# A change to a kernel

A Trainium2 kernel in raw Bass. Each change is traced through the code before it is run; then its result is given, and at the end why.

## The inputs

From the reference program:

~~~python
kernel_name = 'mk_gnn_resnorm_d1_gnn_r8_4d5555'
~~~

The reference program's inputs, by name, type and shape:

~~~text
x: float32 [12500, 128]
src: int32 [200000]
dst: int32 [200000]
edge_type_9: int32 [200000]
L0_gnn_W_msg: float32 [128, 128]
L0_gnn_b_msg: float32 [128]
L0_gnn_edge_embed: float32 [9, 128]
L0_gnn_W_ih: float32 [384, 128]
L0_gnn_W_hh: float32 [384, 128]
L0_gnn_b_ih: float32 [384]
L0_gnn_b_hh: float32 [384]
~~~

## The kernel

This version passes the check below. Parts that the changes do not touch are left out, as marked.

~~~python
import math
import concourse.bass as bass
from concourse import mybir
from contextlib import ExitStack
N, H, E, NT = 12500, 128, 200000, 9
P = 128
G = 4
TILES = 1564
ND = 3584
BN = 256
FB = 128
NQ = ND // FB
CB0 = ND // BN
MOST = 5
HI = 98
HC = HI + 1
TAIL = N - (HI - 1) * P
SPREAD = math.sqrt(E * math.sqrt(ND / N) * (1 - math.sqrt(ND / N)))
T0 = int((E * math.sqrt(ND / N) - 4.5 * SPREAD) // (G * P)) * G
TC = int((E * math.sqrt(ND / N) + 4.5 * SPREAD) // P) + 2
NG = TILES - T0
GROUPS = NG // G
EP = TILES * P
W = 96
NB = 3
RING = 23
KB = 4
OB = 8
ROUNDS = TILES // RING
GP = 256
R = 7 * BN
NBLK = (N + BN - 1) // BN
ACC = N + 100
DUMP = N
EPS = 1e-5
MARGIN = 100.0
PARTS = 8
XU = 4
UNITS = -(-HI // XU)
PRE = 9
PER = 2
LEAD = 4
REST = 4
AHEAD = 3
SWITCH = 22
FIRST = 8
STEPS = (3, 4)
SHIFT = 3
XS = 3 * HI * H // 2
BW = HC * FB // 2
F32 = mybir.dt.float32
BF16 = mybir.dt.bfloat16
F16 = mybir.dt.float16
I32 = mybir.dt.int32
U16 = mybir.dt.uint16
ALU = mybir.AluOpType
ACT = mybir.ActivationFunctionType
AX = mybir.AxisListType.X
ET = mybir.EngineType
def place(rank):
    return N * (rank / E) ** 2
def width(g):
    r = min(E, T0 * P + 512 * (g + 1))
    nodes = 512 * 2.0 * N * r / (E * E)
    return min(W, 4 * math.ceil((nodes + 7.0 * math.sqrt(512.0) * nodes / 512 + 4) / 4))
def tiles_for(n, m):
    mean = E * (math.sqrt((n + m) / N) - math.sqrt(n / N))
    return math.ceil((mean + 5.5 * math.sqrt(mean) + 1) / P)
def dense_windows():
    out, n = [], 0
    while n < ND:
        m = max([1] + [k for k in range(2, MOST + 1) if n % FB + k <= FB and tiles_for(n, k) == 1])
        out.append((n, m, tiles_for(n, m)))
        n += m
    return out
def dense_slots():
    slots, banks, held = [], [], MOST
    for n, m, tiles in dense_windows():
        if held + m > MOST or n % FB == 0:
            banks.append([n, 0, None])
            held = 0
        for k in range(tiles):
            slots.append((n, m, k, tiles, len(banks) - 1, held))
        held += m
        banks[-1][1:] = [held, len(slots) - 1]
    return slots, banks
DS, BANKS = dense_slots()
SLOTS_N = len(DS)
J = -(-SLOTS_N // P)
LAST_BANK = [max(i for i, bk in enumerate(BANKS) if bk[0] // FB == q) for q in range(NQ)]
FIRST_BANK = [min(i for i, bk in enumerate(BANKS) if bk[0] // FB == q) for q in range(NQ)]
def slot_table():
    thr = [float(n) for n, *_ in DS] + [0.0] * (J * P - SLOTS_N)
    off = [float(P * k) for _, _, k, *_ in DS] + [0.0] * (J * P - SLOTS_N)
    end = [float(n + m) if k == t - 1 else -1.0 for n, m, k, t, *_ in DS] + [-1.0] * (J * P - SLOTS_N)
    return [[t[j * P + p] for t in (thr, off, end) for j in range(J)] for p in range(P)]
STAGES = ("hh", "ms", "ih", "rz", "t2", "th", "yt", "turn", "bn", "sd", "ln")
SLOTS = (("hh", "ms"), ("ih", "rz"), (), ("t2", "th", "zero"), ("yt",), (), ("turn",), ("bn", "sd"), ("ln",))
def dense_units():
    units = []
    for q in range(NQ + 1):
        own = [("B", i) for i, d in enumerate(DS) if d[0] // FB == q]
        parts = [("F", q - 1, f) for f in range(PARTS)] if q else []
        dve = sum(0.33 + 0.026 * DS[u[1]][1] for u in own)
        pe = sum(0.04 + 0.0415 * DS[u[1]][1] for u in own) + 2.05 * len(parts)
        mixed = sorted([((k + 0.5) / len(own), u) for k, u in enumerate(own)] +
                       [((k + 0.5) / PARTS, u) for k, u in enumerate(parts)])
        span = max(dve / 0.67, pe / 0.70)
# ... lines 109 to 118 left out
    def pick(g, top):
        if first and added >= 2 * (first[0] + 1):
            return first.pop(0)
        if main and (g >= GROUPS or top - MARGIN >= BN * (main[0] + 1)):
            return main.pop(0)
        return None
    def step(g, top):
        nonlocal done, low, clear
        out = []
        for a in list(active):
            slot = a.pop(0)
            for it in slot:
                if it[0] == "zero":
                    clear = max(clear, BN * (it[2] + 1) + R)
            out += slot
            if not a:
                active.remove(a)
        if late is None:
            free = not active
        else:
            free = len(active) < 2 and (not active or len(SLOTS) - len(active[-1]) >= SHIFT - 1)
        b = pick(g, top) if free else None
        if b is not None:
            slots = [[(s, done, b) for s in slot if s != "zero" or b >= CB0] for slot in SLOTS]
            if b >= CB0:
                low = BN * (b + 1)
                if b > CB0 and (BN * b - ND) % R == 0:
                    slots[0].insert(0, ("wrap", b))
            done += 1
            active.append(slots)
        return out
# ... lines 150 to 182 left out
    while active or first or main:
        items += step(GROUPS, N)
    return items, lb, ub, late
TN = 4 * -(-J // 4)
ITEMS, LB, UB, LATE = schedule()
WG = [width(g) for g in range(GROUPS)]
ORDER = [it[2] for it in ITEMS if it[0] == "hh"]
POS = {b: i for i, b in enumerate(ORDER)}
def updates_before():
    n, start, out = 0, 0, {}
    for it in ITEMS:
        if it[0] in ("G", "end"):
            start = n
        if it[0] == "hh":
            out[("sums", it[1])] = start
        out[it] = n
        if it[0] == "wrap":
            start = n + 2
        n += {"GA": 1, "zero": 1, "wrap": 2}.get(it[0], 0)
    return out
BEFORE = updates_before()
def wing(i, slow):
    return 0 if slow or i < LATE else (i - LATE + 1) % 2
def before(i, slow):
    j = i - 1
    while j >= 0 and wing(j, slow) != wing(i, slow):
        j -= 1
    return j + 1
def gnn_kernel(nc, x, xT, srcT, dstT, typT, dstG, dstC, dstS, dstB, rec, srcA, typA, dstE, low, table,
               wmT, bmsg, emb, wihT, whhT, bih, bhh, out):
    ctx = ExitStack()
    with ctx:
        def sb(name, shape, dt=F32):
            return ctx.enter_context(nc.sbuf_tensor(name, shape, dt))
        def pb(name, shape):
            return ctx.enter_context(nc.psum_tensor(name, shape, F32))
        def sem(name):
            return ctx.enter_context(nc.semaphore(name))
        mem = sb("mem", [P, XS + 2 * (R + W) + 2 * BW])
        xs = mem[:, 0:XS].bitcast(BF16).rearrange("p (h c f) -> p h c f", c=3, h=HI)
        ring = mem[:, XS:XS + 2 * (R + W)].rearrange("p (a n) -> p a n", a=2)
        bw = [mem[:, XS + 2 * (R + W) + k * BW:XS + 2 * (R + W) + (k + 1) * BW] for k in range(2)]
        Bb = [b.bitcast(F16).rearrange("p (h d) -> p h d", h=HC) for b in bw]
# ... lines 226 to 228 left out
        slow_tI = bw[1][:, TILES:2 * TILES].bitcast(I32)
        slow_typ = bw[1][:, 2 * TILES:2 * TILES + TILES // 2].bitcast(F16)
        at = [0]
        def early(n):
            at[0] += n
            assert at[0] <= BW
            return bw[0][:, at[0] - n:at[0]]
        gI = early(2 * G * P).bitcast(I32).rearrange("p (j e) -> p j e", j=2)
        dstI = early(NG).bitcast(I32)
        typI = early(NG).bitcast(I32)
# ... lines 239 to 242 left out
        pre = bw[0][:, 0:2 * J * P].bitcast(F16).rearrange("p (c j e) -> p c j e", c=4, j=J)
        hiI = bw[0][:, 2 * J * P:3 * J * P].bitcast(I32).rearrange("p (j e) -> p j e", j=J)
        idx = sb("idx", [P, NG], I32)
        rel = sb("rel", [P, GROUPS, G], F16)
        typ = sb("typ", [P, NG], F16)
        prm = sb("prm", [P, 4, J * P], F16)
        lo, key, typd, dre = (prm[:, c, :] for c in range(4))
        words = prm[:, :, :].rearrange("p c n -> p (c n)").bitcast(F32)
        fineI = words[:, 0:J * P].bitcast(I32).rearrange("p (j e) -> p j e", j=J)
        fine = words[:, J * P:2 * J * P].rearrange("p (j e) -> p j e", j=J)
        tab = sb("tab", [P, 3, J])
        thr, off, end = (tab[:, k, :] for k in range(3))
        cnt1 = sb("cnt1", [P, J])
# ... lines 256 to 263 left out
        iota = sb("iota", [P, MOST * HC], F16)
# ... lines 265 to 267 left out
        pid = sb("pid", [P, P], BF16)
        xg = sb("xg", [P, RING, 3 * H], BF16)
        ohs = sb("ohs", [P, AHEAD, G * W])
        lbF = ohs[0:1, :, :].rearrange("p a w -> p (a w)")[:, 0:3 * GROUPS]
        tohb = sb("tohb", [P, AHEAD, G, NT], BF16)
        ohk = sb("ohk", [P, KB, MOST * HC + 1], BF16)
        junk = ohk[:, :, :].rearrange("p k n -> p (k n)")
        chk = junk[0:1, 0:6 * GROUPS].bitcast(F32)
        ohl = sb("ohl", [P, KB, P], BF16)
        ohd = sb("ohd", [P, 2, OB, MOST], BF16)
        tohd = sb("tohd", [P, 2, OB, NT], BF16)
        tohs = sb("tohs", [P, NT])
        spare = sb("spare", [P, 1])
        mm = sb("mm", [P, 2, 2])
        den = sb("den", [P, 2, 2, BN])
        wm = sb("wm", [P, H])
        em = sb("em", [NT, H])
        bmb = sb("bmb", [NT, H])
# ... lines 286 to 303 left out
        x_d = nc.dram_tensor("x_split", (N, 3 * H), BF16, kind="Internal").ap()
        g_d = nc.dram_tensor("g_scratch", (2 * GP,), F32, kind="Internal").ap()
        psb = pb("psb", [P, NB, 512])
        psf = pb("psf", [P, 512])
# ... lines 308 to 319 left out
        S = {n: sem(n) for n in names}
# ... lines 321 to 324 left out
        def xg32(slot):
            return xg[:, slot, 0:2 * H].bitcast(F32)
        def onehots(g):
            w = WG[g]
            f = ohs[:, g % AHEAD, 0:G * w]
            halves = f.bitcast(BF16).rearrange("p (g w k) -> p g w k", g=G, k=2)
            return f.rearrange("p (g w) -> p g w", g=G), halves[:, :, :, 1]
        def unit(u):
            return u * XU, min((u + 1) * XU, HI)
        def size(b):
            n = min(BN, N - b * BN)
            return b * BN, n, n // 2
        def read_flag(engine):
            return nc.values_load(flag[0:1, 0:1], engines=[engine], min_val=0, max_val=100,
                                  skip_runtime_bounds_check_because="a count of violated conditions")
        def store(sp, i):
            n0, n, q = size(ORDER[i])
            sp.wait_ge(S["s_ln"], i + 1)
            sp.dma_start(out[n0:n0 + n, :].rearrange("(p s) h -> p (s h)", s=2),
                         yo[0:q, i % 2, :, :].rearrange("p s h -> p (s h)")).then_inc(s_o[i % 2], 16)
# ... lines 345 to 353 left out
            def load_x(u):
                if u >= 4:
                    sp.wait_ge(S["s_p1"], u - 3)
                h0, h1 = unit(u)
                full = min(h1, HI - 1)
                sp.dma_start(x1[:, u % 4, 0:(full - h0) * H].rearrange("p (h f) -> p h f", f=H),
                             x[h0 * P:full * P, :].rearrange("(h p) f -> p h f", p=P)).then_inc(s_xd[u % 4], 16)
                if full < h1:
                    sp.dma_start(x1[0:TAIL, u % 4, (full - h0) * H:(h1 - h0) * H],
                                 x[full * P:N, :]).then_inc(s_xd[u % 4], 16)
# ... lines 364 to 373 left out
            def split_out(u):
                h0, h1 = unit(u)
                full = min(h1, HI - 1)
                sp.wait_ge(S["s_xl"], u + 1)
                sp.dma_start(x_d[h0 * P:full * P, :].rearrange("(h p) f -> p h f", p=P),
                             xs[:, h0:full, :, :].rearrange("p h c f -> p h (c f)")).then_inc(S["s_xw"], 16)
                if full < h1:
                    sp.dma_start(x_d[full * P:N, :],
                                 xs[0:TAIL, full, :, :].rearrange("p c f -> p (c f)")).then_inc(S["s_xw"], 16)
# ... lines 383 to 410 left out
            def gather(p, split, idx=idx):
                if p >= RING:
                    pool.wait_ge(S["s_used"], p - RING + 1)
                pool.indirect_dma_start(
                    out=xg[:, p % RING, :] if split else xg32(p % RING), out_offset=None, in_=x_d if split else x,
                    in_offset=bass.IndirectOffsetOnAxis(ap=idx[:, p:p + 1], axis=0),
                ).then_inc(s_g[p % RING], 16)
# ... lines 418 to 445 left out
        def _(v):
            cnt = [0]
            def link(ins):
                cnt[0] += 1
                ins.then_inc(S["s_d"], 1)
                v.wait_ge(S["s_d"], cnt[0])
            def more(ins):
                cnt[0] += 1
                ins.then_inc(S["s_d"], 1)
            def settle():
                v.wait_ge(S["s_d"], cnt[0])
# ... lines 457 to 472 left out
            v.tensor_reduce(mm[:, 0, :], gI, AX, ALU.min)
            v.tensor_reduce(mm[:, 1, :], gI, AX, ALU.max).then_inc(S["s_mg"], 1)
            more(v.memset(one[:, :], 1.0))
            v.wait_ge(S["s_fine"], 16 * J)
# ... lines 477 to 483 left out
            link(v.tensor_tensor(cnt2[:, :], cnt2[:, :], off, ALU.add))
            v.tensor_scalar(recP[:, :], cnt2[:, :], 3.0, None, ALU.mult).then_inc(S["s_ptr"], 1)
            more(v.memset(ring[:, :, :], 0.0))
            more(v.memset(psg[:, 0:2 * P], 0.0))
            more(v.memset(eps[:, :], EPS))
            v.wait_ge(S["s_so"], 16)
            link(v.tensor_tensor(junk[:, 0:TILES], sortI[:, 0:TILES], sortI[:, 1:TILES + 1], ALU.is_gt))
            link(v.tensor_reduce(badc[:, J:J + 1], junk[:, 0:TILES], AX, ALU.add))
            v.wait_ge(S["s_tl"], 16)
            more(v.tensor_copy(typ[:, :], typI))
            v.wait_ge(S["s_dt"], 16)
            v.wait_ge(S["s_bg"], 16)
            link(v.tensor_scalar(gm[:, 0, 0:GROUPS], gm[:, 0, 0:GROUPS], float(ND), None, ALU.max))
# ... lines 497 to 500 left out
            def part(t, k, n):
                return t[:, k * GROUPS:k * GROUPS + n]
# ... lines 503 to 514 left out
            link(v.tensor_reduce(vi[:, 4:5], vi[:, 0:4], AX, ALU.add))
            v.tensor_scalar(flag[:, :], vi[:, 4:5], 100.0, None, ALU.min).then_inc(S["s_fl"], 1)
            over = chk[:, 0:GROUPS]
            for _ in range((N - ND) // R):
# ... lines 519 to 528 left out
            def final(kind, i, b, slow, seen):
                n0, n, q = size(b)
                k = wing(i, slow)
                _, pB, pC = banks[k]
                r = rzs[k][:, :, 0:n]
                yT = yTs[k]
                o = (n0 - ND) % R
                t = tns[k][:, :, 0:n]
                xx = xb[:, i % 2, 0:n]
                if kind == "t2":
                    v.wait_ge(S["s_rz"], 2 * i + 2)
                    v.wait_ge(S["s_pg"], i + 1)
                    link(v.scalar_tensor_tensor(out=t[:, 0, :], in0=pB[:, 0:n], scalar=bh[:, 2:3],
                                                in1=r[:, 0, :], op0=ALU.add, op1=ALU.mult))
                    v.tensor_tensor(t[:, 1, :], t[:, 0, :], pB[:, BN:BN + n], ALU.add).then_inc(S["s_t2"], 1)
                elif kind == "yt":
                    v.wait_ge(S["s_n"], i + 1)
                    link(v.tensor_tensor(t[:, 0, :], xx, t[:, 2, :], ALU.subtract))
                    link(v.tensor_tensor(t[:, 0, :], t[:, 0, :], r[:, 1, :], ALU.mult))
                    v.wait_ge(S["s_pg"], i + 1)
                    v.scalar_tensor_tensor(out=yT[:, 0:n], in0=xx, scalar=2.0, in1=t[:, 0, :],
                                           op0=ALU.mult, op1=ALU.subtract).then_inc(S["s_y"], 1)
                elif kind == "bn":
                    v.wait_ge(S["s_pt"], i + 1)
                    for s in range(2):
                        more(v.bn_stats(st[0:q, s, :], pC[0:q, BN + s * H:BN + (s + 1) * H]))
                    for s in range(2):
                        v.wait_ge(S["s_d"], cnt[0] - 1 + s)
                        ins = v.bn_aggr(mv[0:q, s, :], st[0:q, s, :])
                    ins.then_inc(S["s_mv"], 1)
                elif kind == "ln":
                    v.wait_ge(S["s_sd"], i + 1)
                    if i >= 2:
                        v.wait_ge(s_o[i % 2], 16 * (i // 2))
                    link(v.reciprocal(rs[0:q, :], sd[0:q, :]))
                    for s in range(2):
                        ins = v.tensor_scalar(yo[0:q, i % 2, s, :], pC[0:q, BN + s * H:BN + (s + 1) * H],
                                              mv[0:q, s, 0:1], rs[0:q, s:s + 1], ALU.subtract, ALU.mult)
                    ins.then_inc(S["s_ln"], 1)
                    v.wait_ge(S["s_ln"], i + 1)
                elif kind == "zero":
                    v.wait_ge(S["s_pm"], i + 1)
                    v.wait_ge(S["s_acc"], seen)
                    v.memset(ring[:, :, o:o + n], 0.0).then_inc(S["s_acc"], 1)
            linked = cnt[0]
            with v.If(bad == 0):
                settle()
                regs = {}
                def prepare(it):
                    if it[0] == "G":
                        g = it[1]
                        b, w = g % AHEAD, WG[g]
                        if g >= AHEAD:
                            v.wait_ge(S["s_grp"], g - AHEAD + 1)
                        v.tensor_tensor(onehots(g)[0], rel[:, g, :].unsqueeze(2).to_broadcast([P, G, w]),
                                        iotaF[:, 0:w].unsqueeze(1).to_broadcast([P, G, w]), ALU.is_equal)
                        v.tensor_tensor(tohb[:, b, :, :],
                                        typ[:, g * G:g * G + G].unsqueeze(2).to_broadcast([P, G, NT]),
                                        iotaF[:, 0:NT].unsqueeze(1).to_broadcast([P, G, NT]),
                                        ALU.is_equal).then_inc(S["s_oh"], 1)
                    elif it[0] == "B":
                        e = it[1]
                        b, w = e % KB, DS[e][1] * HC
                        if e % (4 * P) == 0:
                            v.wait_ge(S["s_te"], 4 * (e // (4 * P) + 1))
                        if e >= KB:
                            v.wait_ge(S["s_kd"], e - KB + 1)
                        if e % OB == 0:
                            m = e // OB % 2
                            v.tensor_tensor(ohd[:, m, :, :], dre[:, e:e + OB].unsqueeze(2).to_broadcast([P, OB, MOST]),
                                            iota[:, 0:MOST].unsqueeze(1).to_broadcast([P, OB, MOST]), ALU.is_equal)
                            v.tensor_tensor(tohd[:, m, :, :], typd[:, e:e + OB].unsqueeze(2).to_broadcast([P, OB, NT]),
                                            iota[:, 0:NT].unsqueeze(1).to_broadcast([P, OB, NT]), ALU.is_equal)
                        v.tensor_scalar(ohl[:, b, :], iota[:, 0:P], lo[:, e:e + 1], None, ALU.is_equal)
                        v.tensor_scalar(ohk[:, b, 0:w], iota[:, 0:w], key[:, e:e + 1], None,
                                        ALU.is_equal).then_inc(S["s_ok"], 1)
                def dense_keys():
                    srcs, dsts, typs = (recI[:, :, :, c] for c in range(3))
                    more(v.tensor_scalar(hiI[:, :, :], srcs, 7, None, ALU.arith_shift_right))
                    more(v.tensor_tensor(pre[:, 3, :, :], dsts, thr.unsqueeze(2).to_broadcast([P, J, P]), ALU.subtract))
                    settle()
                    more(v.tensor_scalar(srcs, srcs, P - 1, None, ALU.bitwise_and))
                    more(v.tensor_scalar(pre[:, 3, :, :], pre[:, 3, :, :], float(MOST + 1), None, ALU.min))
                    settle()
                    v.tensor_copy(pre[:, 0, :, :], srcs)
                    v.scalar_tensor_tensor(out=pre[:, 1, :, :], in0=pre[:, 3, :, :], scalar=float(HC), in1=hiI[:, :, :],
                                           op0=ALU.mult, op1=ALU.add)
                    v.tensor_copy(pre[:, 2, :, :], typs).then_inc(S["s_prm"], 1)
                def load_bases(table, at, k, hi):
                    _, vals = nc.values_load_multi_w_load_instructions(
                        table[0:1, at:at + k], engines=[ET.DVE], min_val=0, max_val=hi,
                        skip_runtime_bounds_check_because="the least destination of a group is a node")
                    return vals
                def consume(it):
                    seen = BEFORE[it]
                    if it[0] == "GA":
# ... lines 625 to 631 left out
                        d = ring[:, :, bass.ds(regs[g], WG[g])]
                        v.tensor_tensor(d, d, g2[:, :, 0:WG[g]], ALU.add).then_inc(S["s_acc"], 1)
                    elif it[0] == "K":
                        dense_keys()
                    elif it[0] == "wrap":
                        v.wait_ge(S["s_acc"], seen)
                        m = ring[:, :, 0:W]
                        v.tensor_tensor(m, m, ring[:, :, R:R + W], ALU.add).then_inc(S["s_acc"], 1)
                        v.wait_ge(S["s_acc"], seen + 1)
                        v.memset(ring[:, :, R:R + W], 0.0).then_inc(S["s_acc"], 1)
                    elif it[0] in STAGES or it[0] == "zero":
                        final(*it, False, seen)
                ahead = {None: [("G", 0)]}
                for kind, back in (("G", AHEAD - 1), ("B", KB - 1)):
                    own = [it for it in ITEMS if it[0] == kind]
                    for a, it in enumerate(own):
                        if it != ("G", 0):
                            ahead.setdefault((own[a - back] if kind == "B" else ("GA", own[a - back][1])) if a >= back
# ... lines 650 to 656 left out
            with v.Else():
# ... lines 658 to 662 left out
                v.wait_ge(S["s_xl"], PRE - 2)
                link(v.memset(mem[:, 0:2 * ACC], 0.0))
                v.wait_ge(S["s_st"], 16)
                link(v.tensor_copy(slow_typ, slow_tI))
                v.drain().then_inc(S["s_sl"], 1)
                with v.Fori(0, ROUNDS) as i:
                    for s in range(RING):
                        t = i * RING + s
                        v.wait_ge(S["s_tr"], t + 1)
                        v.tensor_tensor(tohs[:, :], slow_typ[:, bass.ds(t, 1)].to_broadcast([P, NT]),
                                        iotaF[:, 0:NT], ALU.is_equal).then_inc(S["s_toh"], 1)
                        v.wait_ge(S["s_tr"], t + 2)
                        v.memset(spare[:, :], 0.0)
# ... lines 676 to 688 left out
        def _(pe):
            def split(t):
                if t < UNITS:
                    h0, h1 = unit(t)
                    m = (h1 - h0) * H
                    pe.wait_ge(s_xd[t % 4], 16 * (t // 4 + 1) + (16 if h1 == HI else 0))
                    if t >= 4:
                        pe.wait_ge(S["s_xl"], t - 3)
                    pe.matmul(xbank[t % 4][:, 0:m], ident[:, :], x1[:, t % 4, 0:m], start=True, stop=True,
                              skip_group_check=True)
                    pe.wait_ge(S["s_xc"], t + 1)
                    pe.matmul(xbank[t % 4][:, 0:m], nid[:, :], xs[:, h0:h1, 0, :], start=False,
                              stop=True, skip_group_check=True).then_inc(S["s_p1"], 1)
                if 1 <= t <= UNITS:
                    h0, h1 = unit(t - 1)
                    m = (h1 - h0) * H
                    pe.wait_ge(S["s_xe"], t)
                    pe.matmul(xbank[(t - 1) % 4][:, 0:m], nid[:, :], xs[:, h0:h1, 1, :], start=False,
                              stop=True, skip_group_check=True).then_inc(S["s_p2"], 1)
            pe.wait_ge(S["s_id"], 2)
            pe.wait_ge(S["s_nid"], 1)
# ... lines 710 to 712 left out
            pe.matmul(psb[0:1, 0, 0:J + 1], one[:, :], badc[:, :], start=True, stop=True,
                      skip_group_check=True).then_inc(S["s_sum"], 1)
            pe.wait_ge(S["s_fl"], 1)
            bad = read_flag(ET.PE)
            def final(kind, i, b, slow, seen):
                n0, n, q = size(b)
                xx = xb[:, i % 2, 0:n]
                w = wing(i, slow)
                p = before(i, slow)
                pA, pB, pC = banks[w]
                yT = yTs[w]
                if kind == "hh":
                    if slow:
                        pe.wait_ge(S["s_main"], 1)
                    elif b < CB0:
                        pe.wait_ge(S["s_cp"], 2 * b + 2)
                    else:
                        pe.wait_ge(S["s_acc"], seen)
                    o = (n0 - ND) % R
                    sums = whole[:, :, n0:n0 + n] if slow else \
                        den[:, b % 2, :, 0:n] if b < CB0 else ring[:, :, o:o + n]
                    if p:
                        pe.wait_ge(S["s_ln"], p)
                    if i == 0 and not slow:
                        pe.wait_ge(S["s_xl"], UNITS)
                    if w and p == 0:
                        pe.wait_ge(S["s_eb"], len(BANKS))
                    pe.matmul(pC[:, 0:n], wm[:, :], sums[:, 0, :], start=True, stop=False,
                              skip_group_check=True)
                    pe.matmul(pC[:, 0:n], em[:, :], sums[0:NT, 1, :], start=False, stop=True,
                              skip_group_check=True).then_inc(S["s_pm"], 1)
                    pe.wait_ge(s_x[i % 2], 16 * (i // 2 + 1))
                    if p:
                        pe.wait_ge(S["s_rz"], 2 * p)
                        pe.wait_ge(S["s_t2"], p)
                    for k, (bank, o) in enumerate(((pA, 0), (pA, BN), (pB, 0))):
                        pe.matmul(bank[:, o:o + n], whh[:, k * H:(k + 1) * H], xx, start=(o == 0),
                                  stop=(k == 2), skip_group_check=True)
                elif kind == "ih":
                    pe.wait_ge(S["s_ms"], i + 1)
                    for k, (bank, o) in enumerate(((pA, 0), (pA, BN), (pB, BN))):
                        ins = pe.matmul(bank[:, o:o + n], wih[:, k * H:(k + 1) * H], yT[:, 0:n], start=False,
                                        stop=True, skip_group_check=True)
                    ins.then_inc(S["s_pg"], 1)
                elif kind == "turn":
                    pe.wait_ge(S["s_y"], i + 1)
                    yv = yT[:, 0:n].rearrange("f (p s) -> f s p", s=2)
                    for s in range(2):
                        ins = pe.transpose(pC[0:q, BN + s * H:BN + (s + 1) * H], yv[:, s, :], ident[:, :])
                    ins.then_inc(S["s_pt"], 1)
            with pe.If(bad == 0):
                pe.wait_ge(S["s_id"], 2)
                for it in ITEMS:
                    if it[0] == "G":
# ... lines 767 to 772 left out
                        for j in range(G):
# ... lines 774 to 778 left out
                            else:
                                for c in range(3):
                                    ins = pe.matmul(g2[:, 0, 0:w], xg[:, p % RING, c * H:(c + 1) * H], oh16[:, j, :],
                                                    start=(j == 0 and c == 0), stop=(j == G - 1 and c == 2),
                                                    skip_group_check=True)
                            ins.then_inc(S["s_used"], 1)
                        for j in range(G):
                            ins = pe.matmul(g2[0:NT, 1, 0:w], tohb[:, g % AHEAD, j, :], oh16[:, j, :], start=False,
                                            stop=(j == G - 1), skip_group_check=True)
                        ins.then_inc(S["s_grp"], 1)
                    elif it[0] == "X":
                        split(it[1])
                    elif it[0] == "T":
                        i = it[1]
                        if i == 0:
                            pe.wait_ge(S["s_prm"], 1)
                        if i >= NB:
                            pe.wait_ge(S["s_te"], i - NB + 1)
                        js = range(i // 4 * 4, min(J, i // 4 * 4 + 4))
                        for j in js:
                            ins = pe.matmul(psb[:, i % NB, (j % 4) * P:(j % 4 + 1) * P], pre[:, i % 4, j, :], pid[:, :],
                                            start=True, stop=True, skip_group_check=True)
                        ins.then_inc(S["s_tm"], 1)
                    elif it[0] == "B":
                        e = it[1]
                        n, m, k, tiles, bank, held = DS[e]
                        pe.wait_ge(S["s_ok"], e + 1)
                        if bank >= NB and held == 0 and k == 0:
                            pe.wait_ge(S["s_eb"], bank - NB + 1)
                        o = held * HC
                        c = psb[:, bank % NB, o:o + m * HC]
                        pe.matmul(c, ohl[:, e % KB, :], ohk[:, e % KB, 0:m * HC], start=(k == 0), stop=(k == tiles - 1),
                                  skip_group_check=True)
                        pe.matmul(psb[0:NT, bank % NB, o:o + m * HC].rearrange("p (d h) -> p d h", h=HC)[:, :, HI],
                                  tohd[:, e // OB % 2, e % OB, :], ohd[:, e // OB % 2, e % OB, 0:m], start=False,
                                  stop=(k == tiles - 1), skip_group_check=True).then_inc(S["s_kd"], 1)
                    elif it[0] == "F":
                        _, q, f = it
                        if f == 0:
# ... lines 818 to 820 left out
                            else:
                                pe.wait_ge(S["s_cp"], q)
                        for h in range(HI * f // PARTS, HI * (f + 1) // PARTS):
                            kk = P if h < HI - 1 else TAIL
                            for c in range(3):
                                ins = pe.matmul(psf[:, 0:FB], xs[0:kk, h, c, :], Bb[q % 2][0:kk, h, :],
                                                start=(h == 0 and c == 0), stop=(h == HI - 1 and c == 2),
                                                skip_group_check=True)
                        if f == PARTS - 1:
                            ins.then_inc(S["s_fd"], 1)
                    elif it[0] in STAGES:
                        final(*it, False, BEFORE[("sums", it[1])] if it[0] == "hh" else 0)
            with pe.Else():
                pe.wait_ge(S["s_id"], 2)
                pe.drain().then_inc(S["s_tr"], 1)
                with pe.Fori(0, ROUNDS) as i:
                    for s in range(RING):
# ... lines 838 to 841 left out
                        pe.transpose(g2s[:, 0, :], xg32(s), ident[:, :]).then_inc(S["s_used"], 1)
                        pe.transpose(g2s[0:NT, 1, :], tohs[:, :], ident[:, :]).then_inc(S["s_tr"], 1)
                for i, b in enumerate(ORDER):
                    for s in STAGES:
                        final(s, i, b, True, 0)
        @block.scalar
        def _(act):
# ... lines 849 to 851 left out
            act.dma_start(em[:, :], emb).then_inc(S["s_w"], 16)
            act.dma_start(bmb[:, :], bmsg.partition_broadcast(NT)).then_inc(S["s_w"], 16)
            act.dma_start(wih[:, :], wihT).then_inc(S["s_w"], 16)
            act.dma_start(whh[:, :], whhT).then_inc(S["s_w"], 16)
            act.dma_start(bi[:, :], bih).then_inc(S["s_w"], 16)
            act.dma_start(bh[:, :], bhh).then_inc(S["s_w"], 16)
            def split(t):
                if t < UNITS:
                    h0, h1 = unit(t)
                    act.wait_ge(s_xd[t % 4], 16 * (t // 4 + 1) + (16 if h1 == HI else 0))
                    act.copy(xs[:, h0:h1, 0, :], x1[:, t % 4, 0:(h1 - h0) * H].rearrange("p (h f) -> p h f", f=H)
                             ).then_inc(S["s_xc"], 1)
                for back, c, done, ready in ((1, 1, "s_xe", "s_p1"), (2, 2, "s_xl", "s_p2")):
                    if back <= t < UNITS + back:
                        h0, h1 = unit(t - back)
                        act.wait_ge(S[ready], t - back + 1)
                        act.copy(xs[:, h0:h1, c, :], xbank[(t - back) % 4][:, 0:(h1 - h0) * H]
                                 .rearrange("p (h f) -> p h f", f=H)).then_inc(S[done], 1)
# ... lines 870 to 873 left out
            def final(kind, i, b, slow):
                n0, n, q = size(b)
                w = wing(i, slow)
                p = before(i, slow)
                pA, _, pC = banks[w]
                rz, tn, msg = rzs[w], tns[w], yTs[w]
                if kind == "ms":
                    act.wait_ge(S["s_pm"], i + 1)
                    if p:
                        act.wait_ge(S["s_pt"], p)
                    if w and p == 0:
                        act.wait_ge(S["s_fd"], NQ)
                    act.copy(msg[:, 0:n], pC[:, 0:n]).then_inc(S["s_ms"], 1)
                elif kind == "rz":
                    act.wait_ge(S["s_pg"], i + 1)
                    if p:
                        act.wait_ge(S["s_y"], p)
                    for k in range(2):
                        act.activation(rz[:, k, 0:n], pA[:, k * BN:k * BN + n], ACT.Sigmoid,
                                       bias=bs[:, k:k + 1], scale=1.0 if k == 0 else -1.0).then_inc(S["s_rz"], 1)
                elif kind == "th":
                    act.wait_ge(S["s_t2"], i + 1)
                    act.activation(tn[:, 2, 0:n], tn[:, 1, 0:n], ACT.Tanh, bias=bi[:, 2:3]).then_inc(S["s_n"], 1)
                elif kind == "sd":
                    act.wait_ge(S["s_mv"], i + 1)
                    if i:
                        act.wait_ge(S["s_ln"], i)
                    act.activation(sd[0:q, :], mv[0:q, :, 1], ACT.Sqrt, bias=eps[0:q, 0:1]).then_inc(S["s_sd"], 1)
            with act.If(bad == 0):
                for it in ITEMS:
                    if it[0] == "X":
                        split(it[1])
                    elif it[0] == "T":
                        i = it[1]
                        js = range(i // 4 * 4, min(J, i // 4 * 4 + 4))
                        act.wait_ge(S["s_tm"], i + 1)
                        act.copy(prm[:, i % 4, js[0] * P:(js[-1] + 1) * P],
                                 psb[:, i % NB, 0:len(js) * P]).then_inc(S["s_te"], 1)
                    elif it[0] == "B":
                        e = it[1]
                        bank = DS[e][4]
                        n, held, last = BANKS[bank]
                        if e == last:
                            q = n // FB
                            act.wait_ge(S["s_kd"], e + 1)
                            if q >= 2 and bank == FIRST_BANK[q]:
                                act.wait_ge(S["s_fd"], q - 1)
                                act.wait_ge(S["s_cp"], q - 1)
                            act.copy(Bb[q % 2][:, :, n % FB:n % FB + held],
                                     psb[:, bank % NB, 0:held * HC].rearrange("p (d h) -> p h d", h=HC)
                                     ).then_inc(S["s_eb"], 1)
                    elif it[0] == "C":
                        q = it[1]
                        k, o = q // 2 % 2, q % 2 * FB
                        act.wait_ge(S["s_fd"], q + 1)
                        if q >= 4:
                            act.wait_ge(S["s_pm"], POS[q // 2 - 2] + 1)
                        act.copy(den[0:NT, k, 1, o:o + FB], Bb[q % 2][0:NT, HI, :])
                        act.copy(den[:, k, 0, o:o + FB], psf[:, 0:FB]).then_inc(S["s_cp"], 1)
                    elif it[0] in STAGES:
                        final(*it, False)
            with act.Else():
                act.dma_start(slow_idx, srcA).then_inc(S["s_si"], 16)
                act.dma_start(slow_tI, typA).then_inc(S["s_st"], 16)
                for i, b in enumerate(ORDER):
                    for s in STAGES:
                        final(s, i, b, True)
def kernel(x, src, dst, edge_type_9, L0_gnn_W_msg, L0_gnn_b_msg, L0_gnn_edge_embed, L0_gnn_W_ih,
# ... lines 942 to 946 left out
    def lay(a):
        return np.ascontiguousarray(a)
    def turned(a, fill):
        a = np.asarray(a)
        return np.concatenate([a[cut:], np.full(EP - E, fill, a.dtype), a[:cut]])
    def by_tile(a, fill):
        return lay(turned(a, fill).reshape(TILES, P).T)
    def repeated(a, n):
        return np.concatenate([a, np.repeat(a[-1:], n - a.shape[0])])
    x, src, dst, typ = np.asarray(x), np.asarray(src), np.asarray(dst), np.asarray(edge_type_9)
# ... lines 957 to 959 left out
    def rows(a, fill, part):
        return lay(turned(a, fill)[part].reshape(-1, P).T)
# ... lines 962 to 986 left out
    args = [nc.dram_tensor(f"in_{k}", a.shape, mybir.dt.from_np(a.dtype), kind="ExternalInput").ap()
            for k, a in arrays.items()]
    out = nc.dram_tensor("out_0", (N, H), F32, kind="ExternalOutput").ap()
# ... lines 990 to 993 left out
~~~

## The check

Each version is built for the chip and then run in the instruction-level simulator with its race detector on. The run must end, and the outputs must be finite and agree with the reference within bounds. A version can fail by a data race, a semaphore race, a deadlock, NaN or inf, wrong values, a read of memory that it has not written, or a refusal by the build. The simulator fills memory that was never written with NaN and refuses most reads of bytes that still belong to an earlier tile. The race detector takes semaphore waits and drains, with what follows from them, as order. Queue order serves between TensorE's matmuls and transposes, except in the row-tile case below; on another engine it does not order a compute instruction's write after an earlier compute instruction's read, whatever the distance. It also counts as data races, when nothing orders them, two engines on one PSUM bank and 32-partition quadrant, reads included; two matmuls from different row tiles of one tiling mode into one bank and quadrant; and two Pool instructions in which different Q7 cores both read or both write the same 16 partitions, the cores being counted from each operand's start partition. A wait on an engine's compute instruction covers its earlier compute instructions. Most reads of SBUF or PSUM bytes last written under another tensor's name are refused, padding included.

## Change 1, to the kernel above

~~~diff
--- before.py
+++ after.py
@@ -11,9 +11,9 @@
 FB = 128
 NQ = ND // FB
 CB0 = ND // BN
-MOST = 5
+MOST = 4
 HI = 98
-HC = HI + 1
+HC = NT + HI
 TAIL = N - (HI - 1) * P
 SPREAD = math.sqrt(E * math.sqrt(ND / N) * (1 - math.sqrt(ND / N)))
 T0 = int((E * math.sqrt(ND / N) - 4.5 * SPREAD) // (G * P)) * G
@@ -24,11 +24,11 @@
 W = 96
 NB = 3
 RING = 23
-KB = 4
-OB = 8
+OB = 4
+KB = 2 * OB
 ROUNDS = TILES // RING
 GP = 256
-R = 7 * BN
+R = 6 * BN
 NBLK = (N + BN - 1) // BN
 ACC = N + 100
 DUMP = N
@@ -102,7 +102,7 @@
         own = [("B", i) for i, d in enumerate(DS) if d[0] // FB == q]
         parts = [("F", q - 1, f) for f in range(PARTS)] if q else []
         dve = sum(0.33 + 0.026 * DS[u[1]][1] for u in own)
-        pe = sum(0.04 + 0.0415 * DS[u[1]][1] for u in own) + 2.05 * len(parts)
+        pe = sum(0.03 + 0.045 * DS[u[1]][1] for u in own) + 2.15 * len(parts)
         mixed = sorted([((k + 0.5) / len(own), u) for k, u in enumerate(own)] +
                        [((k + 0.5) / PARTS, u) for k, u in enumerate(parts)])
         span = max(dve / 0.67, pe / 0.70)
@@ -183,7 +183,7 @@
     while active or first or main:
         items += step(GROUPS, N)
     return items, lb, ub, late
-TN = 4 * -(-J // 4)
+TN = 3 * -(-J // 4)
 ITEMS, LB, UB, LATE = schedule()
 WG = [width(g) for g in range(GROUPS)]
 ORDER = [it[2] for it in ITEMS if it[0] == "hh"]
@@ -245,11 +245,11 @@
         idx = sb("idx", [P, NG], I32)
         rel = sb("rel", [P, GROUPS, G], F16)
         typ = sb("typ", [P, NG], F16)
-        prm = sb("prm", [P, 4, J * P], F16)
-        lo, key, typd, dre = (prm[:, c, :] for c in range(4))
+        prm = sb("prm", [P, 3, J * P], F16)
+        lo, key, dtyp = (prm[:, c, :] for c in range(3))
         words = prm[:, :, :].rearrange("p c n -> p (c n)").bitcast(F32)
         fineI = words[:, 0:J * P].bitcast(I32).rearrange("p (j e) -> p j e", j=J)
-        fine = words[:, J * P:2 * J * P].rearrange("p (j e) -> p j e", j=J)
+        fine = mem[:, XS:XS + J * P].rearrange("p (j e) -> p j e", j=J)
         tab = sb("tab", [P, 3, J])
         thr, off, end = (tab[:, k, :] for k in range(3))
         cnt1 = sb("cnt1", [P, J])
@@ -270,16 +270,15 @@
         ohs = sb("ohs", [P, AHEAD, G * W])
         lbF = ohs[0:1, :, :].rearrange("p a w -> p (a w)")[:, 0:3 * GROUPS]
         tohb = sb("tohb", [P, AHEAD, G, NT], BF16)
-        ohk = sb("ohk", [P, KB, MOST * HC + 1], BF16)
+        ohk = sb("ohk", [P, KB, MOST * HC], BF16)
         junk = ohk[:, :, :].rearrange("p k n -> p (k n)")
         chk = junk[0:1, 0:6 * GROUPS].bitcast(F32)
         ohl = sb("ohl", [P, KB, P], BF16)
-        ohd = sb("ohd", [P, 2, OB, MOST], BF16)
-        tohd = sb("tohd", [P, 2, OB, NT], BF16)
+        sel = sb("sel", [P, NT, NT], BF16)
         tohs = sb("tohs", [P, NT])
         spare = sb("spare", [P, 1])
         mm = sb("mm", [P, 2, 2])
-        den = sb("den", [P, 2, 2, BN])
+        den = sb("den", [P, 2, BN])
         wm = sb("wm", [P, H])
         em = sb("em", [NT, H])
         bmb = sb("bmb", [NT, H])
@@ -486,11 +485,13 @@
             more(v.memset(ring[:, :, :], 0.0))
             more(v.memset(psg[:, 0:2 * P], 0.0))
             more(v.memset(eps[:, :], EPS))
+            link(v.memset(sel[:, :, :], 0.0))
+            more(v.memset(sel[:, :, :].rearrange("p t n -> p (t n)")[:, ::NT + 1], 1.0))
             v.wait_ge(S["s_so"], 16)
             link(v.tensor_tensor(junk[:, 0:TILES], sortI[:, 0:TILES], sortI[:, 1:TILES + 1], ALU.is_gt))
             link(v.tensor_reduce(badc[:, J:J + 1], junk[:, 0:TILES], AX, ALU.add))
             v.wait_ge(S["s_tl"], 16)
-            more(v.tensor_copy(typ[:, :], typI))
+            more(v.tensor_scalar(typ[:, :], typI, 0.0, float(NT - 1), ALU.max, ALU.min))
             v.wait_ge(S["s_dt"], 16)
             v.wait_ge(S["s_bg"], 16)
             link(v.tensor_scalar(gm[:, 0, 0:GROUPS], gm[:, 0, 0:GROUPS], float(ND), None, ALU.max))
@@ -590,30 +591,34 @@
                         e = it[1]
                         b, w = e % KB, DS[e][1] * HC
                         if e % (4 * P) == 0:
-                            v.wait_ge(S["s_te"], 4 * (e // (4 * P) + 1))
+                            v.wait_ge(S["s_te"], 3 * (e // (4 * P) + 1))
                         if e >= KB:
                             v.wait_ge(S["s_kd"], e - KB + 1)
-                        if e % OB == 0:
-                            m = e // OB % 2
-                            v.tensor_tensor(ohd[:, m, :, :], dre[:, e:e + OB].unsqueeze(2).to_broadcast([P, OB, MOST]),
-                                            iota[:, 0:MOST].unsqueeze(1).to_broadcast([P, OB, MOST]), ALU.is_equal)
-                            v.tensor_tensor(tohd[:, m, :, :], typd[:, e:e + OB].unsqueeze(2).to_broadcast([P, OB, NT]),
-                                            iota[:, 0:NT].unsqueeze(1).to_broadcast([P, OB, NT]), ALU.is_equal)
                         v.tensor_scalar(ohl[:, b, :], iota[:, 0:P], lo[:, e:e + 1], None, ALU.is_equal)
-                        v.tensor_scalar(ohk[:, b, 0:w], iota[:, 0:w], key[:, e:e + 1], None,
-                                        ALU.is_equal).then_inc(S["s_ok"], 1)
+                        v.tensor_scalar(ohk[:, b, 0:w], iota[:, 0:w], key[:, e:e + 1], None, ALU.is_equal)
+                        if e % OB == OB - 1 or e == SLOTS_N - 1:
+                            a, k = e // OB * OB, e % OB + 1
+                            m = max(DS[i][1] for i in range(a, e + 1))
+                            kinds = ohk[:, a % KB:a % KB + k, 0:m * HC].rearrange("p k (d c) -> p k d c", c=HC)
+                            v.tensor_tensor(kinds[:, :, :, 0:NT],
+                                            dtyp[:, a:e + 1].unsqueeze(2).unsqueeze(3).to_broadcast([P, k, m, NT]),
+                                            iota[:, 0:m * NT].rearrange("p (d t) -> p d t", t=NT).unsqueeze(1)
+                                            .to_broadcast([P, k, m, NT]), ALU.is_equal).then_inc(S["s_ok"], 1)
                 def dense_keys():
                     srcs, dsts, typs = (recI[:, :, :, c] for c in range(3))
                     more(v.tensor_scalar(hiI[:, :, :], srcs, 7, None, ALU.arith_shift_right))
                     more(v.tensor_tensor(pre[:, 3, :, :], dsts, thr.unsqueeze(2).to_broadcast([P, J, P]), ALU.subtract))
+                    more(v.tensor_scalar(pre[:, 2, :, :], typs, 0.0, float(NT - 1), ALU.max, ALU.min))
                     settle()
                     more(v.tensor_scalar(srcs, srcs, P - 1, None, ALU.bitwise_and))
+                    more(v.tensor_scalar(hiI[:, :, :], hiI[:, :, :], float(NT), None, ALU.add))
                     more(v.tensor_scalar(pre[:, 3, :, :], pre[:, 3, :, :], float(MOST + 1), None, ALU.min))
                     settle()
                     v.tensor_copy(pre[:, 0, :, :], srcs)
                     v.scalar_tensor_tensor(out=pre[:, 1, :, :], in0=pre[:, 3, :, :], scalar=float(HC), in1=hiI[:, :, :],
                                            op0=ALU.mult, op1=ALU.add)
-                    v.tensor_copy(pre[:, 2, :, :], typs).then_inc(S["s_prm"], 1)
+                    v.scalar_tensor_tensor(out=pre[:, 2, :, :], in0=pre[:, 3, :, :], scalar=float(NT),
+                                           in1=pre[:, 2, :, :], op0=ALU.mult, op1=ALU.add).then_inc(S["s_prm"], 1)
                 def load_bases(table, at, k, hi):
                     _, vals = nc.values_load_multi_w_load_instructions(
                         table[0:1, at:at + k], engines=[ET.DVE], min_val=0, max_val=hi,
@@ -663,7 +668,7 @@
                 v.wait_ge(S["s_xl"], PRE - 2)
                 link(v.memset(mem[:, 0:2 * ACC], 0.0))
                 v.wait_ge(S["s_st"], 16)
-                link(v.tensor_copy(slow_typ, slow_tI))
+                link(v.tensor_scalar(slow_typ, slow_tI, 0.0, float(NT - 1), ALU.max, ALU.min))
                 v.drain().then_inc(S["s_sl"], 1)
                 with v.Fori(0, ROUNDS) as i:
                     for s in range(RING):
@@ -730,7 +735,7 @@
                         pe.wait_ge(S["s_acc"], seen)
                     o = (n0 - ND) % R
                     sums = whole[:, :, n0:n0 + n] if slow else \
-                        den[:, b % 2, :, 0:n] if b < CB0 else ring[:, :, o:o + n]
+                        den[:, :, 0:n] if b < CB0 else ring[:, :, o:o + n]
                     if p:
                         pe.wait_ge(S["s_ln"], p)
                     if i == 0 and not slow:
@@ -794,24 +799,21 @@
                             pe.wait_ge(S["s_prm"], 1)
                         if i >= NB:
                             pe.wait_ge(S["s_te"], i - NB + 1)
-                        js = range(i // 4 * 4, min(J, i // 4 * 4 + 4))
+                        js = range(i // 3 * 4, min(J, i // 3 * 4 + 4))
                         for j in js:
-                            ins = pe.matmul(psb[:, i % NB, (j % 4) * P:(j % 4 + 1) * P], pre[:, i % 4, j, :], pid[:, :],
+                            ins = pe.matmul(psb[:, i % NB, (j % 4) * P:(j % 4 + 1) * P], pre[:, i % 3, j, :], pid[:, :],
                                             start=True, stop=True, skip_group_check=True)
                         ins.then_inc(S["s_tm"], 1)
                     elif it[0] == "B":
                         e = it[1]
                         n, m, k, tiles, bank, held = DS[e]
-                        pe.wait_ge(S["s_ok"], e + 1)
+                        if e % OB == 0:
+                            pe.wait_ge(S["s_ok"], e // OB + 1)
                         if bank >= NB and held == 0 and k == 0:
                             pe.wait_ge(S["s_eb"], bank - NB + 1)
                         o = held * HC
-                        c = psb[:, bank % NB, o:o + m * HC]
-                        pe.matmul(c, ohl[:, e % KB, :], ohk[:, e % KB, 0:m * HC], start=(k == 0), stop=(k == tiles - 1),
-                                  skip_group_check=True)
-                        pe.matmul(psb[0:NT, bank % NB, o:o + m * HC].rearrange("p (d h) -> p d h", h=HC)[:, :, HI],
-                                  tohd[:, e // OB % 2, e % OB, :], ohd[:, e // OB % 2, e % OB, 0:m], start=False,
-                                  stop=(k == tiles - 1), skip_group_check=True).then_inc(S["s_kd"], 1)
+                        pe.matmul(psb[:, bank % NB, o:o + m * HC], ohl[:, e % KB, :], ohk[:, e % KB, 0:m * HC],
+                                  start=(k == 0), stop=(k == tiles - 1), skip_group_check=True).then_inc(S["s_kd"], 1)
                     elif it[0] == "F":
                         _, q, f = it
                         if f == 0:
@@ -823,10 +825,13 @@
                         for h in range(HI * f // PARTS, HI * (f + 1) // PARTS):
                             kk = P if h < HI - 1 else TAIL
                             for c in range(3):
-                                ins = pe.matmul(psf[:, 0:FB], xs[0:kk, h, c, :], Bb[q % 2][0:kk, h, :],
+                                ins = pe.matmul(psf[:, 0:FB], xs[0:kk, h, c, :], Bb[q % 2][0:kk, NT + h, :],
                                                 start=(h == 0 and c == 0), stop=(h == HI - 1 and c == 2),
                                                 skip_group_check=True)
                         if f == PARTS - 1:
+                            for t in range(NT):
+                                ins = pe.matmul(psf[0:NT, FB:2 * FB], sel[:, t, :], Bb[q % 2][:, t, :], start=False,
+                                                stop=(t == NT - 1), skip_group_check=True)
                             ins.then_inc(S["s_fd"], 1)
                     elif it[0] in STAGES:
                         final(*it, False, BEFORE[("sums", it[1])] if it[0] == "hh" else 0)
@@ -905,9 +910,9 @@
                         split(it[1])
                     elif it[0] == "T":
                         i = it[1]
-                        js = range(i // 4 * 4, min(J, i // 4 * 4 + 4))
+                        js = range(i // 3 * 4, min(J, i // 3 * 4 + 4))
                         act.wait_ge(S["s_tm"], i + 1)
-                        act.copy(prm[:, i % 4, js[0] * P:(js[-1] + 1) * P],
+                        act.copy(prm[:, i % 3, js[0] * P:(js[-1] + 1) * P],
                                  psb[:, i % NB, 0:len(js) * P]).then_inc(S["s_te"], 1)
                     elif it[0] == "B":
                         e = it[1]
@@ -918,18 +923,17 @@
                             act.wait_ge(S["s_kd"], e + 1)
                             if q >= 2 and bank == FIRST_BANK[q]:
                                 act.wait_ge(S["s_fd"], q - 1)
-                                act.wait_ge(S["s_cp"], q - 1)
                             act.copy(Bb[q % 2][:, :, n % FB:n % FB + held],
                                      psb[:, bank % NB, 0:held * HC].rearrange("p (d h) -> p h d", h=HC)
                                      ).then_inc(S["s_eb"], 1)
                     elif it[0] == "C":
                         q = it[1]
-                        k, o = q // 2 % 2, q % 2 * FB
+                        o = q % 2 * FB
                         act.wait_ge(S["s_fd"], q + 1)
-                        if q >= 4:
-                            act.wait_ge(S["s_pm"], POS[q // 2 - 2] + 1)
-                        act.copy(den[0:NT, k, 1, o:o + FB], Bb[q % 2][0:NT, HI, :])
-                        act.copy(den[:, k, 0, o:o + FB], psf[:, 0:FB]).then_inc(S["s_cp"], 1)
+                        if q >= 2:
+                            act.wait_ge(S["s_pm"], POS[q // 2 - 1] + 1)
+                        act.copy(den[0:NT, 1, o:o + FB], psf[0:NT, FB:2 * FB])
+                        act.copy(den[:, 0, o:o + FB], psf[:, 0:FB]).then_inc(S["s_cp"], 1)
                     elif it[0] in STAGES:
                         final(*it, False)
             with act.Else():
~~~

### Trace

1. Hunks in order.
 - Constants: MOST 5→4, HC 99→107, OB 8→4, KB 4→8, R 1792→1536.
 - `pe` cost estimate; TN = 3 per four J.
 - prm has 3 rows (lo, key, dtyp); fine moves into mem at XS.
 - ohk has 8 slots of 428; ohd/tohd dropped, sel added; den single.
 - DVE set-up: sel memsets, typ clamp.
 - prepare B: the kind one-hot goes into ohk columns, s_ok once per four slots.
 - dense_keys: key offset by NT, dtyp = 9d+type.
 - Slow typ clamp; hh reads the single den.
 - PE T: i//3, i%3. PE B: one matmul, s_ok per group. PE F: NT+h, plus nine sel matmuls into psf[0:NT, FB:2FB].
 - ACT T indices, Bb copy loses its s_cp wait, C copies type counts from psf and waits s_pm one block back.

2. Space. mem: 18816 + 2·1632 + 2·6848 = 35776 words, before 18816 + 2·1888 + 2·6336 = 35264: +2048 B. ohk 8·428·2 = 6848 against 3968: +2880 B. ohl +1024 B, ohd/tohd −448 B, sel +162 B, den −2048 B, iota about −134 B. prm loses about J·256 B. Density 894/sqrt(n) edges per node gives roughly 1700 slots, so J is about 14 and prm loses about 3584 B. The net is near zero. bw[1] starts at 22080+6848 = 28928, exactly as before (22592+6336), so `mem[:, 0:2 * ACC]` (25200) still stays below slow_tI.

3. Does the moved fine fit and survive? J·P is about 1792 words, the ring region 3264. It lies in tensor mem, as ring does. `more(v.memset(ring[:, :, :], 0.0))` overwrites it, but `link(v.tensor_tensor(cnt2[:, :], cnt2[:, :], off, ALU.add))` comes first and waits for its own completion, which covers earlier DVE instructions. The lines writing and reading fine are left out. fineI needs J·P words; prm has 1.5·J·P.

4. T loop. i=0,1,2 handle rows 0,1,2 of j 0..3; i=3 starts j 4..7; the last i=TN−1 handles row 2 of the last group of j. The DVE wait at e=512g is 3(g+1), the count after the three rows of group g. The dtyp batch a..e never crosses a 512 boundary because 4 divides 512.

5. Key arithmetic. key = 107d + hi + 9, with hi ≤ 97. For d=0 it lies in 9..106; for d=−1 the maximum is −1, no match; for d≥m it is at least 107m+9, outside w. dtyp = 9d+type; for d=−1 the maximum is −1. The clamp min is 5, so key ≤ 5·107+106 = 641, exact in F16. The in-place write of pre[:, 2] follows `settle()`, which also covers `pre[:, 3]` and hiI. The kind columns 0..8 of each d get zero from the key comparison, then the type one-hot; entries outside the window match nothing that the matmul reads. A slot narrower than the group maximum m receives extra kind columns beyond its own w; PE reads only `0:m * HC` with its own m.

6. s_ok/s_kd. Group 0: DVE prepares e=0..3 with no s_kd wait, the tensor_tensor raises s_ok to 1, and PE at e=0 waits 1. Group 2 (e=8..11): slots 0..3, waits s_kd 1..4, so matmuls 0..3 are done before the batch write over slots 0..3. Middle: e=400 waits s_ok 101, raised in prepare(403). With back = KB−1 = 7, prepare(403) hangs on item B(396) and waits s_kd ≥ 396, that is matmuls 0..395, all ahead of PE's B(400). No cycle. The last group, even if partial, increments at `e == SLOTS_N - 1`, so PE's e//4+1 is met. The trigger for the first seven slots is partly left out.

7. Can the batch write race with the tensor_scalar writes it overlaps? `v.tensor_scalar(ohk[:, b, 0:w], ...)` is followed with no wait by `v.tensor_tensor(kinds[:, :, :, 0:NT], ...)` on the same bytes. This is a write after a write on one strict-FIFO engine, with no read between. The check denies queue order for a write after an earlier read; it does not list this pair as a race. The Trainium skill, in its VectorE page, describes a DRAIN after each op which keeps the next from starting until the pipe is empty, and warns that this gives no safe read-after-write; neither instruction reads ohk. PE reads only after s_ok on the later write, which covers the earlier ones. The concern does not close with full certainty, since sel's two memsets do carry a `link`.

8. Operand shape. kinds has dims [P, k, m, 9] with steps 428, 107, 1: three free dims. The inputs broadcast in the same three. The skill's DVE page gives tensor_tensor three 3-D patterns, and its SBUF page keeps partitions outside the step pairs in the channel count, so it fits.

9. sel. `[:, ::NT + 1]` over 81 elements hits 0,10,..,80, the nine with t=n. `link` orders the zeros first. PE reads sel after `pe.wait_ge(S["s_fl"], 1)`, raised by a later DVE instruction, so both memsets are covered. Matmul t adds the partition sum of Bb[:, t, :] into row t only; others add zero.

10. psf accumulation. The h=0, c=0 matmul has start=True on 128 partitions, which clears the written-bits of the whole 2 KiB bank in all quadrants (PSUM page of the skill). Columns 128:256 are then clear; sel's t=0 with start=False overwrites, t=1..8 accumulate. `s_fd` rises on the last sel matmul. ACT reads both column ranges after s_fd q+1, and the next F waits `pe.wait_ge(S["s_cp"], q)`, raised on the second ACT copy. No bank conflict.

11. The removed s_cp before the Bb copy. ACT C no longer reads Bb, so only F's reads matter; s_fd q−1 covers F of q−2, sel matmuls included.

12. Single den: can C(q) deadlock? C(2) waits s_pm POS[0]+1, which is hh of block 0. hh(0) needs s_cp 2, from C(0) and C(1). F(3) on PE waits s_cp 3, hence hh(0) must precede F(3) in PE order, and its ACT prerequisites must precede C(2). pick offers block 0 once `added >= 2`, and takes it at the next step when no block is active. A block lasts nine steps; a pair of dense quarters costs roughly 70 µs in the estimate, so more than nine group steps look likely per pair. Exact placement is left out in schedule. Within one den, C(2b) overwrites only after s_pm of block b−1, so no race.

13. R = 6·BN. o+n ≤ R still holds, since R is a multiple of BN. The wrap condition uses the same R; (12500−3584)//1536 = 5 subtractions leave at most 1535. If bounds tightened, data outside them would raise the flag and take the slow path, whose buffers closed in step 2. How schedule derives the bounds is left out.

14. Weighing. No printed line shows a certain fault. The riskiest new access is the batch write over fresh ohk bytes; FIFO order with no reader between, and s_ok on the later write, close it short of a stated rule for the detector. The next risk is the C wait of step 12, resting on partly hidden item order. The forecast is a pass, with a data race as the chief alternative.

Verdict before the run: it passes the check (chance of passing: 68 in 100).

### Result

The version failed with a data race.

~~~text
RaceCondition: Single-core race (core 0)
WRITE(ohk) without proper synchronization with prior op WRITE(ohk) which is DVE instruction #92, but this WRITE is only synchronized with DVE instructions through #90.
Prior Instruction I-9468 : DVE TensorScalarPtr out=[dt.bfloat16@ohk_set:[[3424, 128], [1, 107]]] in=[dt.float16@iota_set:[[428, 128], [1, 107]], dt.float16@prm_set+1792:[[5376, 128], [1, 1]]] op0=AluOpType.is_equal reverse0=False op1=AluOpType.bypass reverse1=False apply_transpose=False is_tensor_scalar_addr=False is_scalar_tensor_tensor=False is_tensor_tensor_scan=False negate_second_output=False 
Current Instruction I-9475 : DVE TensorTensor out=[dt.bfloat16@ohk_set:[[3424, 128], [428, 4], [1, 9]]] in=[dt.float16@prm_set+3584:[[5376, 128], [1, 4], [0, 9]], dt.float16@iota_set:[[428, 128], [0, 4], [1, 9]]] op=AluOpType.is_equal  update:S[s_ok]++1
~~~

## Trying a fix

Step 7 names this pair: I-9468 is the `ohk` key write (#92), I-9475 the batched `kinds` write, ordered only through #90. The repair can count the key writes and wait for them before the batch; `more` and `settle()` do so, while `s_ok` stays on the batch.

~~~diff
--- before.py
+++ after.py
@@ -596,6 +596,7 @@
                             v.wait_ge(S["s_kd"], e - KB + 1)
                         v.tensor_scalar(ohl[:, b, :], iota[:, 0:P], lo[:, e:e + 1], None, ALU.is_equal)
-                        v.tensor_scalar(ohk[:, b, 0:w], iota[:, 0:w], key[:, e:e + 1], None, ALU.is_equal)
+                        more(v.tensor_scalar(ohk[:, b, 0:w], iota[:, 0:w], key[:, e:e + 1], None, ALU.is_equal))
                         if e % OB == OB - 1 or e == SLOTS_N - 1:
+                            settle()
                             a, k = e // OB * OB, e % OB + 1
                             m = max(DS[i][1] for i in range(a, e + 1))
~~~

The wait on `s_d` follows the last key write of the group, so it covers every key write that the batch overlaps. The same engine raises and awaits `s_d` in program order, so no cycle arises, and no space is added. The later `bn` waits use the running `cnt[0]`. The remaining risk is a hidden second fault: the placement of `C` items against `s_pm`, or the bounds that the smaller `R` gives. Chance of passing: 80 in 100.

The patched version passed the check.

The pass confirms that `more` and `settle()` close the reported race, and it bears out the item order around `C` and the smaller `R` under this check; the patched version was not run on a chip. The patch cures the fault and keeps the whole change. It gives up any overlap between a group's last key write and its batch. Counting the last key write of each group alone would order the same.

## Why change 1 failed

The deciding rule comes from the check: semaphore waits and drains, with what follows from them, count as order, and queue order by itself serves between TensorE instructions, except across row tiles. Before the change each `ohk` slot was written once between PE reads, and its reuse stood behind `s_kd`.

Harm on a chip is unclear. The Trainium skill's VectorE page warns that its DRAIN is no data-visibility fence, and the measurement it gives there is of a read after a write; the pair here is two writes.

The trace in hindsight. Step 7 found the exact pair and still let it through: "The check denies queue order for a write after an earlier read; it does not list this pair as a race." That reads one named case as the whole rule. The check grants queue order between TensorE instructions, except across row tiles, and takes waits and drains as order elsewhere.

The same step leans on a DRAIN "which keeps the next from starting until the pipe is empty", while the skill's VectorE page adds that a next op that is not held starts earlier. The diff itself gave the sign: the two `sel` memsets, also overlapping DVE writes, are separated by `link`, which the step mentions and sets aside. Step 14 then says that FIFO order and `s_ok` close the access; `s_ok` orders PE's later reads, not the two writes. Its sentence "No printed line shows a certain fault" is false under this check too: both writes are printed, with no wait or drain between them.

Step 12's worry about the `C` wait did not come true: the patched version ran to the end.

To carry over. When a change makes one instruction overwrite part of what an earlier one on the same engine wrote, and the engine is not TensorE, find the semaphore wait or drain, direct or through another engine, that orders the two writes; under this check, queue order on such an engine does not supply it.
